# A change to a kernel

A Trainium2 kernel in raw Bass. Each change is traced through the code before it is run; then its result is given, and at the end why.

## The inputs

From the reference program:

~~~python
kernel_name = 'mk_adaln_attn_ffn_d1_seqx_r4_05c4d5'
~~~

The reference program's inputs, by name, type and shape:

~~~text
x: float32 [2, 1024, 256]
cond_1024: float32 [2, 256]
L0_cond_gate_w: float32 [768, 4]
L0_cond_gate_b: float32 [4]
L0_cond_time_w: float32 [256, 8]
L0_cond_time_b: float32 [8]
L0_cond_ew1: float32 [4, 256, 1024]
L0_cond_eb1: float32 [4, 1024]
L0_cond_ew2: float32 [4, 1024, 256]
L0_cond_eb2: float32 [4, 256]
L0_cond_sw1: float32 [256, 1024]
L0_cond_sb1: float32 [1024]
L0_cond_sw2: float32 [1024, 256]
L0_cond_sb2: float32 [256]
L0_attn_w_qkv: float32 [768, 256]
L0_attn_w_proj: float32 [256, 256]
L0_cond2_conv_b: float32 [256]
L0_cond2_Wp: float32 [256, 128]
L0_cond2_bp: float32 [128]
L0_cond2_Ws: float32 [256, 64]
L0_cond2_bs: float32 [64]
L0_cond2_A_log: float32 [64]
L0_cond2_dt_log: float32 [64]
L0_cond2_Wo: float32 [64, 256]
L0_cond2_bo: float32 [256]
L0_ffn_Wr: float32 [256, 8]
L0_ffn_br: float32 [8]
L0_ffn_W1: float32 [8, 256, 1024]
L0_ffn_W2: float32 [8, 1024, 256]
~~~

## The kernel

This version passes the check below. Parts that the changes do not touch are left out, as marked.

~~~python
from contextlib import ExitStack
import concourse.bass as bass
from concourse import mybir
F32 = mybir.dt.float32
F32R = mybir.dt.float32r
BF16 = mybir.dt.bfloat16
I32 = mybir.dt.int32
ALU = mybir.AluOpType
ACT = mybir.ActivationFunctionType
AX = mybir.AxisListType.X
P = 128
NB, L, C = 2, 1024, 256
CK = C // P
T = NB * L
LT = L // P
TT = T // P
FF = 1024
FC = FF // P
NE, TOPK = 4, 2
# ... lines 20 to 26 left out
N = 64
RE = 8
ROW = C + 2
NO_TOKEN = 2.0 * T
TILES = (T - RE) // P + RE
# ... lines 32 to 40 left out
def layer_kernel(nc, a, out):
    with ExitStack() as ctx:
        def sem(name):
            return ctx.enter_context(nc.semaphore(name))
# ... lines 45 to 48 left out
        def sb(name, shape, dt, at=None):
            size = 1
            for s in shape[1:]:
                size *= s
            size *= 2 if dt == BF16 else 4
            if at is None:
                at = cursor
            off = at[0]
            at[0] = off + -(-size // 32) * 32
            assert at[0] <= base + ARENA, (name, at[0] - base - ARENA)
            return nc.alloc_sbuf_tensor_at(name, shape, dt, offset=off)
        ident = sb("ident", [P, P], F32)
        x_tm = sb("x_tm", [P, TT, C], F32)
        v_tm = sb("v_tm", [P, TT, C], F32)
        projT = sb("projT", [P, CK, C], F32)
        cond_col = sb("cond_col", [P, CK, NB], F32)
# ... lines 65 to 67 left out
        time_bias = sb("time_bias", [NB, 2 * NE], F32)
        eb2_col = sb("eb2_col", [P, CK, NE], F32)
        sb2_col = sb("sb2_col", [P, CK], F32)
        b1_col = sb("b1_col", [P, STEPS * FC], F32)
        convb_col = sb("convb_col", [P, CK], F32)
        bp_b = sb("bp_b", [P, 1], F32)
        bp_c = sb("bp_c", [P, 1], F32)
# ... lines 75 to 82 stand in the diff
        region_mask = sb("region_mask", [P, LT, 3], F32)
        tri = sb("tri", [P, P], F32)
# ... lines 85 to 88 left out
        iota_tile = sb("iota_tile", [P, TILES], F32)
        pick_row = sb("pick_row", [NB, NB, P], F32)
        reg_sum = sb("reg_sum", [P, CK, NB, 3], F32)
        gate_in = sb("gate_in", [P, 3, CK, NB], F32)
        sil = sb("sil", [P, 3, CK, NB], F32)
        gs = sb("gs", [NB, 12, 8], F32)
# ... lines 95 to 100 left out
        decay = sb("decay", [P, 7], F32)
# ... lines 102 to 104 left out
        tile_i = sb("tile_i", [P, TILES], I32)
        stage = cursor[0]
# ... lines 107 to 114 stand in the diff
        w1l = [sb(f"w1l_{i}", [P, CK, P], F32R, at) for i in range(4)]
        w2h = [sb(f"w2h_{i}", [P, C], F32R, at) for i in range(4)]
# ... lines 117 to 120 left out
        y_hi = sb("y_hi", [P, CK, L], F32R, at)
        y_lo = sb("y_lo", [P, CK, L], F32R, at)
# ... lines 123 to 127 left out
        at = [after_qk]
        vn_tm = sb("vn_tm", [P, TT, C], F32, at)
        parts = [sb(f"parts_{i}", [P, 3, L], BF16, at) for i in range(2)]
# ... lines 131 to 134 left out
        pexp = [sb(f"pexp_{i}", [P, HG, L], F32, [stage + i * 16384]) for i in range(2)]
        at = [after_parts]
        q_stack = [sb(f"q_stack_{i}", [TERMS * D, HG, L], BF16, at) for i in range(2)]
        k_stack = [sb(f"k_stack_{i}", [TERMS * D, HG, L], BF16, at) for i in range(2)]
# ... lines 139 to 151 left out
        at = [stage]
# ... lines 153 to 155 left out
        gate_e = sb("gate_e", [P, L], F32, at)
# ... lines 157 to 164 left out
        tl = sb("tl", [P, TILES, RE], F32, at)
        tf = sb("tf", [P, TILES], F32, at)
        sl = sb("sl", [P, TT], F32, at)
        under_route = -(-(at[0] - top) // WE)
        at = [stage]
# ... lines 170 to 179 left out
        def bank(i):
            return psum[:, i, :]
        parts_d = nc.dram_tensor("parts_d", [NB, 4, 3, P, L], BF16).ap()
        sorted_d = nc.dram_tensor("sorted_d", [TILES * P, ROW], F32).ap()
        x2_d = nc.dram_tensor("x2_d", [T, C], F32).ap()
        out_rows = out.rearrange("b l c -> (b l) c")
        x_in = [sem(f"x_in{b}") for b in range(NB)]
# ... lines 187 to 198 stand in the diff
        gate_step = sem("gate_step")
        gate_rows_made = sem("gate_rows_made")
        gate_wide = sem("gate_wide")
        experts_known = sem("experts_known")
# ... lines 203 to 249 left out
        decay_step = sem("decay_step")
        decay_step2 = sem("decay_step2")
        decay_e = sem("decay_e")
# ... lines 253 to 290 left out
            shape[axis] = n
            return v.to_broadcast(shape)
# ... lines 293 to 302 stand in the diff
            for b in range(NB):
                sp.dma_start(x_tm[:, b * LT:(b + 1) * LT, :],
                             a["x"][b].rearrange("(i p) c -> p i c", p=P)).then_inc(x_in[b], 16)
            sp.dma_start(qkv_raw[:], a["w_qkv"].rearrange("(r p) c -> p r c", p=P)).then_inc(wproj_in, 16)
            sp.dma_start(proj_raw[:], a["w_proj"].rearrange("(r p) c -> p r c", p=P)).then_inc(wproj_in, 16)
            chosen = {}
            def load_pair(s, i, k):
                n = 4 * s + 2 * i + k
                after(sp, w_split, 2 * n - 2)
# ... lines 312 to 318 left out
                sp.dma_start(raw1[k][:], w1.rearrange("(k p) f -> p k f", p=P)[:, :, bass.ds(f0, 2 * P)])\
                    .then_inc(raw_in[k], 16)
                sp.dma_start(raw2[k][:], w2.rearrange("(f p) c -> p f c", p=P)[:, bass.ds(f0 // P, 2), :])\
# ... lines 322 to 329 stand in the diff
                                 wide(empty_row[:], 1, TILES)).then_inc(empty_filled, 16)
                    for s1 in range(1, STEPS):
                        src = a["sb1"]
                        if s1 % 3:
                            b, k = s1 // 3, s1 % 3 - 1
                            chosen[s1] = sp.value_load(expert_i[0:1, b, k:k + 1], min_val=0, max_val=NE - 1)
                            src = a["eb1"][bass.ds(chosen[s1], 1), :].rearrange("e f -> (e f)")
                        sp.dma_start(b1_col[:, s1 * FC:(s1 + 1) * FC], col(src),
                                     allow_slow_non_contiguous=True).then_inc(b1_in, 16)
# ... lines 339 to 341 left out
            for b in range(NB):
                for k in range(4):
                    u = 4 * b + k
                    sp.wait_ge(part3, 2 * u + 2)
                    sp.dma_start(parts_d[b, k].rearrange("s p n -> p s n"), parts[u % 2][:])\
                        .then_inc(parts_out[u % 2], 16)
            def load_stacks(g):
                b, hg = g // (H // HG), g % (H // HG)
                cq = hg // 2
                r = slice(HG * D * (hg % 2), HG * D * (hg % 2) + HG * D)
                if g >= 2:
                    sp.wait_ge(scored, HG * LT * (g - 1))
                for kk, (stack, order) in enumerate(((q_stack, Q_PART), (k_stack, K_PART))):
                    if g < 2 or hg % 2 == 0:
                        u = 4 * b + cq + 2 * kk
                        sp.wait_ge(parts_out[u % 2], 16 * (u // 2 + 1))
# ... lines 358 to 361 left out
            def load_expert(e):
                at_e = w_all[:, RE - 1 - e, :]
                sp.dma_start(at_e[:, 0:CK * FF].rearrange("p (k f) -> p k f", k=CK),
                             a["W1"][e].rearrange("(k p) f -> p k f", p=P)).then_inc(expert_in[e], 16)
                sp.dma_start(at_e[:, CK * FF:].rearrange("p (f c) -> p f c", f=FC),
# ... lines 367 to 372 left out
            for b in range(NB):
                sp.wait_ge(x2_done, (b + 1) * LT // 2)
                sp.dma_start(x2_d[b * L:(b + 1) * L, :].rearrange("(i p) c -> p i c", p=P),
                             x_tm[:, b * LT:(b + 1) * LT, :]).then_inc(x2_stored, 16)
            sp.wait_ge(proj_made, TT // 2)
            sp.wait_ge(ctxT_out, TT // 2)
            for e in range(spare, RE - under_route):
                load_expert(e)
            sp.wait_ge(slots_done, 2)
            sp.wait_ge(x3_turned, TT // 2)
            for e in range(RE - under_route, RE):
                load_expert(e)
            sp.wait_ge(scattered, 16 * TT)
            def load_tile(s, i):
                if not isinstance(s, int) or s >= 2:
# ... lines 388 to 395 stand in the diff
            for i in range(2):
                sp.wait_ge(out_stored[i], 16 * ((TILES + 1 - i) // 2))
            sp.wait_ge(empty_filled, 17)
        @block.gpsimd
        def _(pool):
            steps = [0]
            def link(ins):
                steps[0] += 1
                ins.then_inc(pool_step, 1)
                pool.wait_ge(pool_step, steps[0])
            pool.memset(ident[:], 0.0)
# ... lines 407 to 412 stand in the diff
            pool.affine_select(out=tri[:], in_=tri[:], compare_op=ALU.is_gt, fill=0.0, base=0,
                               pattern=[[1, P]], channel_multiplier=-1)
            pool.affine_select(out=pick_row[:], in_=pick_row[:], compare_op=ALU.not_equal, fill=1.0, base=0,
                               pattern=[[-1, NB], [0, P]], channel_multiplier=1)
            for r, (first, last) in enumerate(REGION):
                link(pool.affine_select(out=region_mask[:, :, r], in_=region_mask[:, :, r],
                                        compare_op=ALU.is_ge, fill=0.0, base=last - 1,
                                        pattern=[[-P, LT]], channel_multiplier=-1))
            for r, (first, last) in enumerate(REGION):
                pool.affine_select(out=region_mask[:, :, r], in_=region_mask[:, :, r],
# ... lines 423 to 428 left out
            pool.iota(iota_tile[:], pattern=[[1, TILES]], base=0, channel_multiplier=0,
# ... lines 430 to 471 left out
            for i in range(TT):
                pool.indirect_dma_start(out=sorted_d[:, :],
                                        out_offset=bass.IndirectOffsetOnAxis(ap=slot_i[:, i:i + 1], axis=0),
                                        in_=x3_tm[:, i, :], in_offset=None,
                                        bounds_check=TILES * P - 1).then_inc(scattered, 16)
# ... lines 477 to 481 left out
            def load_x2(s, i):
# ... lines 483 to 485 left out
                pool.indirect_dma_start(out=x2s[i][:], out_offset=None, in_=x2_d[:, :],
                                        in_offset=bass.IndirectOffsetOnAxis(ap=tok_s[i][:, 0:1], axis=0),
                                        bounds_check=T - 1, oob_is_err=False).then_inc(x2s_in[i], 16)
            def store_tile(s, i):
                pool.wait_ge(fo_out, s + 1)
                pool.sem_inc(pool_passed, 1)
                pool.indirect_dma_start(out=out_rows,
                                        out_offset=bass.IndirectOffsetOnAxis(ap=tok_s[i][:, 0:1], axis=0),
                                        in_=fo[i][:], in_offset=None,
                                        bounds_check=T - 1, oob_is_err=False).then_inc(out_stored[i], 16)
# ... lines 496 to 498 left out
            with pool.Fori(1, TILES - 2, 2) as s:
# ... lines 500 to 503 left out
            load_x2(TILES - 1, 0)
            store_tile(TILES - 2, 1)
            store_tile(TILES - 1, 0)
        @block.scalar
        def _(act):
            for dst, src in ((cond_col[:, 0, :], a["cond"][:, 0:P].rearrange("b p -> p b")),
                             (cond_col[:, 1, :], a["cond"][:, P:C].rearrange("b p -> p b")),
# ... lines 511 to 556 stand in the diff
                    act.wait_ge(hid_made, v + 1)
                    after(act, h_split, v - 3)
                    act.sem_inc(act_passed, 1)
                    act.activation(hid[k % 4][:], bank(k % 4), ACT.Gelu_apprx_tanh,
                                   bias=b1_col[:, bass.ds(4 * q + k // 2, 1)]).then_inc(gelu_done, 1)
# ... lines 562 to 570 left out
            with act.Fori(2, QB) as q:
# ... lines 572 to 574 left out
            with act.Fori(QB, QUADS) as q:
# ... lines 576 to 578 left out
            for b in range(NB):
                r = slice(b * LT, (b + 1) * LT)
# ... lines 581 to 598 left out
            def exps(g):
                for u in range(HG * LT):
# ... lines 601 to 603 left out
                    if j == 0:
                        after(act, av_done, LT * g + mt - 1)
# ... lines 606 to 611 stand in the diff
            for w in range(TT // 2):
                act.wait_ge(ctx_turned, w + 1)
                after(act, proj_made, w - 1)
                act.copy(ctxT[w % 2][:].rearrange("p i k n -> p (i k n)"), bank(w % 2))\
                    .then_inc(ctxT_out, 1)
            for w in range(TT // 2):
# ... lines 618 to 623 stand in the diff
                act.activation(gate_c[:, c], bank(4 + n), ACT.Tanh, bias=bp_c[:, 0:1]).then_inc(tanh_done, 1)
            for n in range(2):
# ... lines 626 to 631 stand in the diff
                act.activation(gate_e[:, c], gate_e[:, c], ACT.Ln, bias=1.0).then_inc(soft_log, 1)
            for w in range(8):
                act.wait_ge(x3T_made, w + 1)
                act.activation(x3T[:, w % 2, 512 * (w // 2):512 * (w // 2) + 512], bank(w % 4), ACT.Identity,
                               bias=bo_col[:, w % 2:w % 2 + 1]).then_inc(x3T_out, 1)
# ... lines 637 to 654 left out
            with act.Fori(1, TILES, 2) as s:
# ... lines 656 to 660 left out
        def _(dve):
            def chain(s):
                n = [0]
                def link(ins, *also):
                    n[0] += 1
                    ins.then_inc(s, 1)
                    dve.wait_ge(s, n[0])
# ... lines 668 to 683 stand in the diff
                    src = src.rearrange("p (k r) -> p k r", k=CK)
# ... lines 685 to 696 stand in the diff
            link(dve.tensor_tensor(gate_in[:, 2], part[1], part[2], ALU.add))
# ... lines 698 to 703 stand in the diff
            link(dve.tensor_scalar(gs[:, 2, 0:NE], gs[:, 1, 0:NE], 1.0, None, ALU.add))
            link(dve.tensor_tensor(gs[:, 3, 0:NE], gs[:, 0, 0:NE], gs[:, 2, 0:NE], ALU.mult))
            link(dve.tensor_tensor(gs[:, 4, 0:NE], gs[:, 3, 0:NE], gs[:, 1, NE:2 * NE], ALU.add))
            link(dve.tensor_reduce(gsc[:, 0:1], gs[:, 4, 0:NE], AX, ALU.max))
            dve.tensor_scalar(gs[:, 5, 0:NE], gs[:, 4, 0:NE], gsc[:, 0:1], None, ALU.subtract)\
                .then_inc(gate_logits, 1)
            dve.wait_ge(gate_exp, 2)
            link(dve.tensor_reduce(gsc[:, 1:2], gs[:, 6, 0:NE], AX, ALU.add))
            link(dve.reciprocal(gsc[:, 2:3], gsc[:, 1:2]))
            link(dve.tensor_scalar(gs[:, 7, 0:NE], gs[:, 6, 0:NE], gsc[:, 2:3], None, ALU.mult))
            for k in range(TOPK):
                left = gs[:, 7 if k == 0 else 10, 0:NE]
                link(dve.tensor_reduce(gsc[:, 3 + k:4 + k], left, AX, ALU.max))
                link(dve.tensor_scalar(gs[:, 11, 0:NE], left, gsc[:, 3 + k:4 + k], None, ALU.is_equal))
                link(stt(gs[:, 11, 0:NE], gs[:, 11, 0:NE], -8.0, iota_e[0:NB, 0:NE], ALU.mult, ALU.add))
                link(dve.tensor_reduce(gsc[:, 5 + k:6 + k], gs[:, 11, 0:NE], AX, ALU.min))
                link(dve.tensor_scalar(gs[:, 8 + k, 0:NE], gs[:, 11, 0:NE], gsc[:, 5 + k:6 + k], None,
                                       ALU.is_equal))
                if k == 0:
                    link(stt(gs[:, 10, 0:NE], gs[:, 8, 0:NE], -2.0, left, ALU.mult, ALU.add))
            link(dve.tensor_scalar(gsc[:, 7:8], gsc[:, 3:4], gsc[:, 4:5], 1e-8, ALU.add, ALU.add))
            link(dve.reciprocal(gsc[:, 8:9], gsc[:, 7:8]))
            link(dve.tensor_scalar(gs[:, 5, 0:2], gsc[:, 3:5], gsc[:, 8:9], None, ALU.mult))
            link(dve.tensor_scalar(gs[:, 5, 2:4], gsc[:, 5:7], 8.0, None, ALU.add))
            link(dve.tensor_scalar(gs[:, 10, 0:NE], gs[:, 8, 0:NE], gs[:, 5, 0:1], None, ALU.mult))
            stt(gs[:, 5, 4:8], gs[:, 9, 0:NE], gs[:, 5, 1:2], gs[:, 10, 0:NE], ALU.mult, ALU.add)\
                .then_inc(gate_rows_made, 1)
            dve.wait_ge(gate_wide, 1)
            link(dve.tensor_copy(picked[:].rearrange("p b n -> p (b n)"), bank(6)[:, 0:16]))
            dve.tensor_copy(expert_i[:], picked[0:1, :, 2:4]).then_inc(experts_known, 1)
            link(dve.memset(scale_col[:], 1.0))
            by_pass = scale_col[:].rearrange("p (b j q) r -> p b j q r", b=NB, j=3)
            for q in range(2):
                for r, left_out in ((0, 2.0), (1, 1.0)):
# ... lines 738 to 743 stand in the diff
            link(dve.tensor_tensor(bias[2], of[0], of[3], ALU.add))
            link(dve.tensor_tensor(bias[0], bias[2], of[1], ALU.add))
            link(dve.tensor_tensor(bias[1], bias[2], of[2], ALU.add))
            link(dve.tensor_tensor(bias[2], bias[0], of[2], ALU.add))
            for b in range(NB):
                link(dve.tensor_tensor(bias_col[:, :, b, :], bias_col[:, :, b, :], wide(sb2_col[:], 2, 3),
                                       ALU.add))
            def split_quad(q):
                for k in range(8):
# ... lines 753 to 757 left out
                    for n, (x0, x1, r) in enumerate(cuts):
                        ins = dve.tensor_scalar(hh[k % 4][:, x0:x1], hid[k % 4][:, x0:x1], w[r], None, ALU.mult)
                    ins.then_inc(h_part, 1)
                    dve.wait_ge(h_part, v + 1)
                    for n, (x0, x1, r) in enumerate(cuts):
                        ins = stt(hl[k % 4][:, x0:x1], hid[k % 4][:, x0:x1], w[r],
                                  hh[k % 4][:, x0:x1].bitcast(F32), ALU.mult, ALU.subtract)
                    ins.then_inc(h_split, 1)
            def y_out(b):
# ... lines 767 to 775 left out
                for n in range(4):
# ... lines 777 to 779 left out
                    for x0, x1, r in CUTS[t]:
                        ins = stt(y_lo[:, c, 512 * t + x0:512 * t + x1], y[:, x0:x1],
# ... lines 782 to 787 stand in the diff
            y_out(0)
            with dve.Fori(QB, QUADS) as q:
                split_quad(q)
            y_out(1)
            link = chain(norm_step)
            for b in range(NB):
                r = slice(b * LT, (b + 1) * LT)
# ... lines 795 to 797 left out
                dve.tensor_scalar(ssum[:, :, 0:2 * H], ssum[:, :, 0:2 * H], 1.0 / D, RMS_EPS, ALU.mult, ALU.add)\
# ... lines 799 to 802 left out
                for n in range(2):
                    qk = qk_tm[:, r, n * C:(n + 1) * C].rearrange("p i (h d) -> p i h d", d=D)
                    dve.tensor_tensor(qk, qk, wide(ssum[:, :, n * H:(n + 1) * H], 3, D), ALU.mult)
                dve.tensor_tensor(vn_tm[:, r, :].rearrange("p i (h d) -> p i h d", d=D),
                                  v_tm[:, r, :].rearrange("p i (h d) -> p i h d", d=D),
                                  wide(ssum[:, :, 2 * H:], 3, D), ALU.mult).then_inc(normed, 1)
# ... lines 809 to 823 left out
            def finish_group(b, hg):
# ... lines 825 to 835 left out
                dve.tensor_tensor(y_tm[:], y[:, :, :, 0:D], wide(y_r[:], 3, D), ALU.mult).then_inc(y_read, 1)
                dve.wait_ge(y_read, g + 1)
                dve.tensor_tensor(y_dot[:], y_tm[:], vn, ALU.mult).then_inc(post_step, 1)
# ... lines 839 to 841 left out
                dve.tensor_tensor(y_dot[:], vn, wide(y_d[:], 3, D), ALU.mult).then_inc(post_step, 1)
# ... lines 843 to 846 left out
            with dve.Fori(1, H // HG) as hg:
                finish_group(0, hg)
            with dve.Fori(0, H // HG) as hg:
                finish_group(1, hg)
            for w in range(TT // 2):
                dve.wait_ge(proj_made, w + 1)
# ... lines 853 to 858 stand in the diff
                    s = slice(b * L, (b + 1) * L)
                    dve.tensor_scalar(convT[:, c, s], x2T[:, c, s], cond_col[:, c, 1:2], convb_col[:, c:c + 1],
                                      ALU.mult, ALU.add).then_inc(conv_part, 1)
                for c in range(CK):
                    dve.wait_ge(conv_part, 2 * b + c + 1)
                    s = slice(b * L + 1, (b + 1) * L)
                    ins = stt(convT[:, c, s], x2T[:, c, b * L:(b + 1) * L - 1], cond_col[:, c, 0:1],
                              convT[:, c, s], ALU.mult, ALU.add)
                ins.then_inc(conv_done, 1)
            dve.wait_ge(decay_e, 2)
            link = chain(decay_step2)
            link(stt(decay[:, 4:6], decay[:, 0:2], 0.0, decay[:, 2:4], ALU.max, ALU.add))
            link(dve.tensor_tensor(decay[:, 6:7], decay[:, 4:5], decay[:, 5:6], ALU.mult))
            link(dve.tensor_scalar(decay[:, 6:7], decay[:, 6:7], -1.0, 1.0, ALU.mult, ALU.add))
            link = chain(seq_step)
            for n in range(2):
                c = slice(512 * n, 512 * n + 512)
                dve.wait_ge(seq_made, 3 * n + 1)
                link(dve.tensor_scalar(gate_b[:, c], bank(n), bp_b[:, 0:1], None, ALU.add))
                stt(gate_e[:, c], gate_b[:, c], -1.0, gate_b[:, c], ALU.mult, ALU.min).then_inc(neg_abs, 1)
                dve.wait_ge(seq_made, 3 * n + 2)
                link(dve.tensor_scalar(seq_u[:, c], bank(2 + n), bs_col[:, 0:1], None, ALU.add))
            for n in range(2):
                c = slice(512 * n, 512 * n + 512)
                dve.wait_ge(soft_log, n + 1)
                link(stt(gate_b[:, c], gate_b[:, c], 0.0, gate_e[:, c], ALU.max, ALU.add))
                link(stt(gate_b[:, c], gate_b[:, c], decay[:, 5:6], seq_u[:, c], ALU.mult, ALU.mult))
            link(dve.tensor_tensor_scan(gate_e[:], decay[:, 6:7].to_broadcast([P, L]), gate_b[:], 0.0,
                                        ALU.mult, ALU.add))
            dve.wait_ge(tanh_done, 2)
            dve.tensor_tensor(gate_e[:], gate_e[:], gate_c[:], ALU.mult).then_inc(state_out, 1)
            link = chain(rstep)
            dve.wait_ge(logits_made, 1)
            dve.tensor_tensor(route[:], bank(7)[:, 0:TT * RE].rearrange("p (i e) -> p i e", e=RE),
                              wide(br_row[:], 1, TT), ALU.add).then_inc(logits_out, 1)
# ... lines 894 to 896 left out
            link(stt(rt[1][:], rt[0][:], -float(RE), wide(iota_e[:], 1, TT), ALU.mult, ALU.add))
# ... lines 898 to 901 left out
            stt(onehot[:], wide(iota_e[:], 1, TT), -float(RE), wide(sl[:], 2, RE), ALU.add, ALU.is_equal)\
# ... lines 903 to 907 left out
            while step < TT:
                src, dst = rt[k], rt[k + 1]
# ... lines 910 to 928 left out
            dve.tensor_scalar(tile_i[:], tf[:], -1.0, float(RE - 1), ALU.mult, ALU.add).then_inc(slots_done, 1)
            def x_tile(s, i):
                dve.wait_ge(xs_turned, s + 1)
                after(dve, fh_made, s - 1)
                dve.tensor_copy(xsT[i][:].rearrange("p k n -> p (k n)"), bank(6)[:, 0:C]).then_inc(xsT_out, 1)
# ... lines 934 to 942 left out
            def o_tile(s, i, n):
# ... lines 944 to 947 left out
                stt(fo[i][:], bank(7)[:, 0:C], prob_s[i][:, 0:1], x2s[i][:], ALU.mult, ALU.add)\
                    .then_inc(fo_out, 1)
            def tile(s, i, n, last=False):
                h_tile(s, i)
                if not last:
                    tail(s + 1, 1 - i, n + i)
                o_tile(s, i, n)
            dve.wait_ge(scattered, 16 * TT)
# ... lines 956 to 964 stand in the diff
                x_tile(2 * m + 4, 0)
            tile(TILES - 2, 1, (TILES - 3) // 2)
# ... lines 967 to 976 stand in the diff
                    pe.wait_ge(lo_out, m - 7)
                for n in range(4):
                    if m < 8:
                        c, i = m % 2, 4 * (m // 2) + n
                        src = x_tm[:, i, c * P:(c + 1) * P]
                    elif m < 10:
                        src = qkv_raw[:, n, (m - 8) * P:(m - 7) * P]
                    else:
                        c, r = n // 2, n % 2
# ... lines 986 to 1011 stand in the diff
                return ins
            def up(b, v, k):
                j, t = k // 2, k % 2
                u = v // 2 if isinstance(v, int) else None
# ... lines 1016 to 1024 stand in the diff
                j, t = k // 2, k % 2
                pe.wait_ge(h_split, v + 1)
                for c in range(CK):
                    s = slice(c * P, (c + 1) * P)
                    ins = three(bank(4 + 2 * t + c), (w2h[j][:, s], w2l[j][:, s]), (hh[k % 4][:], hl[k % 4][:]),
# ... lines 1030 to 1039 left out
                up(b, 8 * (q + 1) + k, k)
            for b in range(NB):
# ... lines 1042 to 1051 stand in the diff
                quad(b, q0 + QB - 1, last=True)
                pe.wait_ge(y_split, 4 * b + 4)
                pe.wait_ge(lo_out, 11)
                pe.wait_ge(gelu_done, (b + 1) * 8 * QB)
                for i in range(LT):
                    if i >= 2:
                        pe.wait_ge(qkv_out, b * LT + i - 1)
                    s = slice(i * P, (i + 1) * P)
                    for c in range(CK):
                        three(bank(2 * i % 4), (y_hi[:, c, s], y_lo[:, c, s]),
                              (wq_h[:, c, 0:2 * C], wq_l[:, c, 0:2 * C]), c == 0, c == CK - 1)
                    for c in range(CK):
                        ins = three(bank((2 * i + 1) % 4)[:, 0:C], (y_hi[:, c, s], y_lo[:, c, s]),
# ... lines 1065 to 1154 left out
            for w in range(TT // 2):
                pe.wait_ge(x2_done, 2 * (w // 2) + 2)
                after(pe, x2T_out, w - 3)
                for n in range(4):
# ... lines 1159 to 1164 stand in the diff
                for k, (w, src) in enumerate(((wp_sb[:, :, 0:N], convT), (ws_sb[:], x2T),
                                              (wp_sb[:, :, N:2 * N], convT))):
                    for c in range(CK):
                        for b in range(NB):
                            s = slice(b * L + 512 * n, b * L + 512 * n + 512)
                            ins = pe.matmul(psum[half[b], 2 * k + n, :], w[:, c, :], src[:, c, s],
                                            start=(c == 0), stop=(c == CK - 1))
                    ins.then_inc(seq_made, 1)
            pe.wait_ge(state_out, 1)
# ... lines 1174 to 1180 stand in the diff
                for c in range(CK):
                    ins = pe.matmul(bank(7)[:, i * RE:(i + 1) * RE], x3T[:, c, i * P:(i + 1) * P], wr_sb[:, c, :],
# ... lines 1183 to 1234 left out
            def tile(s, i, n, up=True, turn=True):
                turn_h(s, i)
                if up:
                    expert_up(s + 1, 1 - i)
                expert_down(s, i)
                if turn:
                    turn_x(s + 2, i, n)
# ... lines 1242 to 1274 left out
~~~

## The check

Each version is built for the chip and then run in the instruction-level simulator with its race detector on. The run must end, and the outputs must be finite and agree with the reference within bounds. A version can fail by a data race, a semaphore race, a deadlock, NaN or inf, wrong values, a read of memory that it has not written, or a refusal by the build. The simulator fills memory that was never written with NaN and refuses most reads of bytes that still belong to an earlier tile.

## Change 1, to the kernel above

~~~diff
--- before.py
+++ after.py
@@ -75,8 +75,7 @@
         bs_col = sb("bs_col", [P, 1], F32)
         wp_sb = sb("wp_sb", [P, CK, 2 * N], F32)
         ws_sb = sb("ws_sb", [P, CK, N], F32)
-        wo_sb = sb("wo_sb", [P, C], F32)
-        bo_row = sb("bo_row", [P, C], F32)
+        wo_sb = sb("wo_sb", [P, NB, C], F32)
         bo_col = sb("bo_col", [P, CK], F32)
         wr_sb = sb("wr_sb", [P, CK, RE], F32)
         br_row = sb("br_row", [P, RE], F32)
@@ -107,8 +106,8 @@
         at = [stage]
         qk_tm = sb("qk_tm", [P, TT, 2 * C], F32, at)
         after_qk = at[0]
-        x_hi = sb("x_hi", [P, CK, T], F32R, at)
-        x_lo = sb("x_lo", [P, CK, T], F32R, at)
+        x_hi = [sb(f"x_hi{b}", [P, CK, L], F32R, at) for b in range(NB)]
+        x_lo = [sb(f"x_lo{b}", [P, CK, L], F32R, at) for b in range(NB)]
         raw1 = [sb(f"raw1_{i}", [P, CK, 2 * P], F32, at) for i in range(2)]
         raw2 = [sb(f"raw2_{i}", [P, 2, C], F32, at) for i in range(2)]
         w1h = [sb(f"w1h_{i}", [P, CK, P], F32R, at) for i in range(4)]
@@ -187,12 +186,16 @@
         const_in = sem("const_in")
         wproj_in = sem("wproj_in")
         b1_in = sem("b1_in")
+        bias_in = sem("bias_in")
+        late_in = sem("late_in")
+        wo_base = sem("wo_base")
         consts_made = sem("consts_made")
         pool_step = sem("pool_step")
         setup_filled = sem("setup_filled")
         hi_out = sem("hi_out")
         lo_out = sem("lo_out")
         region_sums = sem("region_sums")
+        sums_out = sem("sums_out")
         gate_in_made = sem("gate_in_made")
         gate_logits = sem("gate_logits")
         gate_exp = sem("gate_exp")
@@ -293,10 +296,20 @@
         def after(eng, s, value):
             if not isinstance(value, int) or value > 0:
                 eng.wait_ge(s, value)
-        CONSTS = 28
-        row = lambda ap: ap.rearrange("(a n) -> a n", a=1)
+        CONSTS = 6
         col = lambda ap: ap.rearrange("(k p) -> p k", p=P)
         half = [slice(N * b, N * b + N) for b in range(NB)]
+        one = lambda ap: ap.rearrange("(n a) -> n a", a=1)
+        late_consts = [(convb_col[:], col(a["conv_b"])), (bo_col[:], col(a["bo"])),
+                       (wp_sb[:], a["Wp"].rearrange("(k p) n -> p k n", p=P)),
+                       (ws_sb[:], a["Ws"].rearrange("(k p) n -> p k n", p=P)),
+                       (wr_sb[:], a["Wr"].rearrange("(k p) e -> p k e", p=P)),
+                       (br_row[:], a["br"].partition_broadcast(P))]
+        for b in range(NB):
+            late_consts += [(wo_sb[half[b], b, :], a["Wo"]), (bp_b[half[b], :], one(a["bp"][0:N])),
+                            (bp_c[half[b], :], one(a["bp"][N:2 * N])), (bs_col[half[b], :], one(a["bs"])),
+                            (decay[half[b], 0:1], one(a["A_log"])), (decay[half[b], 1:2], one(a["dt_log"]))]
+        LATE = len(late_consts)
         block = ctx.enter_context(nc.Block())
         @block.sync
         def _(sp):
@@ -322,8 +335,15 @@
                     .then_inc(raw_in[k], 16)
             sp.dma_start(b1_col[:, 0:FC], col(a["sb1"]),
                          allow_slow_non_contiguous=True).then_inc(b1_in, 16)
+            for dst, src in ((eb2_col[:, 0, :], a["eb2"][:, 0:P].rearrange("e p -> p e")),
+                             (eb2_col[:, 1, :], a["eb2"][:, P:C].rearrange("e p -> p e")),
+                             (sb2_col[:], col(a["sb2"]))):
+                sp.dma_start(dst, src, allow_slow_non_contiguous=True).then_inc(bias_in, 16)
             for s in range(STEPS):
                 if s == 1:
+                    sp.wait_ge(wo_base, 1)
+                    for dst, src in late_consts:
+                        sp.dma_start(dst, src, allow_slow_non_contiguous=True).then_inc(late_in, 16)
                     sp.wait_ge(experts_known, 1)
                     sp.wait_ge(empty_filled, 1)
                     sp.dma_start(sorted_d.rearrange("(s p) c -> p s c", p=P),
@@ -388,8 +408,9 @@
                     sp.wait_ge(xs_turned, s - 1)
                     sp.wait_ge(tail_read, s - 1)
                 sp.dma_start(xs[i][:], sorted_d[bass.ds(s * P, P), :]).then_inc(xs_in[i], 16)
-            load_tile(0, 0)
-            with sp.Fori(1, TILES - 1, 2) as s:
+            for s in range(3):
+                load_tile(s, s % 2)
+            with sp.Fori(3, TILES - 1, 2) as s:
                 load_tile(s, 1)
                 load_tile(s + 1, 0)
             sp.wait_ge(x2_stored, 16 * NB)
@@ -407,6 +428,7 @@
             pool.memset(ones[:], 1.0)
             pool.memset(tri[:], 1.0)
             pool.memset(region_mask[:], 1.0)
+            pool.memset(wo_sb[:], 0.0).then_inc(wo_base, 1)
             link(pool.memset(pick_row[:], 0.0))
             pool.affine_select(out=ident[:], in_=ident[:], compare_op=ALU.not_equal, fill=1.0, base=0,
                                pattern=[[-1, P]], channel_multiplier=1)
@@ -511,46 +533,25 @@
                              (gate_rows[:], a["gate_w"].rearrange("(r p) e -> p r e", p=P)),
                              (time_rows[:], a["time_w"].rearrange("(r p) e -> p r e", p=P)),
                              (gate_bias[:], a["gate_b"].partition_broadcast(NB)),
-                             (time_bias[:], a["time_b"].partition_broadcast(NB)),
-                             (eb2_col[:, 0, :], a["eb2"][:, 0:P].rearrange("e p -> p e")),
-                             (eb2_col[:, 1, :], a["eb2"][:, P:C].rearrange("e p -> p e")),
-                             (sb2_col[:], col(a["sb2"])),
-                             (convb_col[:], col(a["conv_b"])),
-                             (bo_col[:], col(a["bo"])),
-                             (bo_row[:], a["bo"].partition_broadcast(P)),
-                             (wp_sb[:], a["Wp"].rearrange("(k p) n -> p k n", p=P)),
-                             (ws_sb[:], a["Ws"].rearrange("(k p) n -> p k n", p=P)),
-                             (wr_sb[:], a["Wr"].rearrange("(k p) e -> p k e", p=P)),
-                             (br_row[:], a["br"].partition_broadcast(P))):
+                             (time_bias[:], a["time_b"].partition_broadcast(NB))):
                 act.dma_start(dst, src, allow_slow_non_contiguous=True).then_inc(const_in, 16)
-            for b in range(NB):
-                h = half[b]
-                one = lambda ap: ap.rearrange("(n a) -> n a", a=1)
-                for dst, src in ((wo_sb[h, :], a["Wo"]), (bp_b[h, :], one(a["bp"][0:N])),
-                                 (bp_c[h, :], one(a["bp"][N:2 * N])), (bs_col[h, :], one(a["bs"])),
-                                 (decay[h, 0:1], one(a["A_log"])), (decay[h, 1:2], one(a["dt_log"]))):
-                    act.dma_start(dst, src, allow_slow_non_contiguous=True).then_inc(const_in, 16)
             def hi_parts(m):
                 act.wait_ge(setup_filled, m + 1)
                 b, src = m % 8, bank(m % 8)
                 if m < 8:
-                    dst = x_hi[:, m % 2, 512 * (m // 2):512 * (m // 2) + 512]
+                    dst = x_hi[m // 4][:, m % 2, 512 * (m // 2 % 2):512 * (m // 2 % 2) + 512]
                 elif m < 10:
                     dst = wq_h[:, m - 8, 0:512]
                 else:
                     src = src.rearrange("p (k r) -> p k r", k=CK)
                     dst = wq_h[:, :, 512:768] if m == 10 else projT[:]
                 act.copy(dst, src).then_inc(hi_out, 1)
+            act.wait_ge(const_in, 16 * CONSTS)
+            act.activation(sil[:, 0], cond_col[:], ACT.Exp, scale=-1.0).then_inc(gate_exp, 1)
             for m in range(12):
                 hi_parts(m)
-            act.wait_ge(const_in, 16 * CONSTS)
-            act.activation(sil[:, 0], cond_col[:], ACT.Exp, scale=-1.0).then_inc(gate_exp, 1)
-            act.wait_ge(decay_step, 2)
-            act.activation(decay[:, 2:4], decay[:, 2:4], ACT.Exp).then_inc(decay_e, 1)
             act.wait_ge(gate_logits, 2)
             act.activation(gs[:, 6, 0:NE], gs[:, 5, 0:NE], ACT.Exp).then_inc(gate_exp, 1)
-            act.wait_ge(decay_e, 1)
-            act.activation(decay[:, 2:4], decay[:, 2:4], ACT.Ln, bias=1.0).then_inc(decay_e, 1)
             def gelu_quad(q):
                 for k in range(8):
                     v = 8 * q + k
@@ -606,6 +607,8 @@
                     act.activation(pexp[mt % 2][:, j, :].rearrange("p (h n) -> p h n", h=2),
                                    psum[:, 2 * r:2 * r + 2, :], ACT.Exp, scale=D ** -0.5)\
                         .then_inc(exp_done, 1)
+            act.wait_ge(decay_step, 2)
+            act.activation(decay[:, 2:4], decay[:, 2:4], ACT.Exp).then_inc(decay_e, 1)
             exps(0)
             with act.Fori(1, GROUPS) as g:
                 exps(g)
@@ -618,6 +621,7 @@
                 act.wait_ge(x2_turned, w + 1)
                 act.copy(x2T[:, w % 2, 512 * (w // 2):512 * (w // 2) + 512], bank(4 + w % 4))\
                     .then_inc(x2T_out, 1)
+            act.wait_ge(late_in, 16 * LATE)
             for n in range(2):
                 c = slice(512 * n, 512 * n + 512)
                 act.wait_ge(seq_made, 3 * n + 3)
@@ -626,6 +630,8 @@
                 c = slice(512 * n, 512 * n + 512)
                 act.wait_ge(neg_abs, n + 1)
                 act.activation(gate_e[:, c], gate_e[:, c], ACT.Exp).then_inc(soft_exp, 1)
+            act.wait_ge(decay_e, 1)
+            act.activation(decay[:, 2:4], decay[:, 2:4], ACT.Ln, bias=1.0).then_inc(decay_e, 1)
             for n in range(2):
                 c = slice(512 * n, 512 * n + 512)
                 act.wait_ge(soft_exp, n + 1)
@@ -668,16 +674,12 @@
                 return link
             def stt(out, in0, scalar, in1, op0, op1):
                 return dve.scalar_tensor_tensor(out=out, in0=in0, scalar=scalar, in1=in1, op0=op0, op1=op1)
-            dve.wait_ge(const_in, 16 * CONSTS)
-            dve.tensor_scalar(decay[:, 2:4], decay[:, 0:2], -1.0, None, ALU.mult).then_inc(decay_step, 1)
-            dve.wait_ge(decay_step, 1)
-            dve.tensor_tensor(decay[:, 2:4], decay[:, 2:4], decay[:, 0:2], ALU.min).then_inc(decay_step, 1)
-            for m in range(11):
+            def lo_part(m):
                 dve.wait_ge(hi_out, m + 1)
                 src = bank(m % 8)
                 if m < 8:
-                    c = slice(512 * (m // 2), 512 * (m // 2) + 512)
-                    dst, hi = x_lo[:, m % 2, c], x_hi[:, m % 2, c]
+                    c = slice(512 * (m // 2 % 2), 512 * (m // 2 % 2) + 512)
+                    dst, hi = x_lo[m // 4][:, m % 2, c], x_hi[m // 4][:, m % 2, c]
                 elif m < 10:
                     dst, hi = wq_l[:, m - 8, 0:512], wq_h[:, m - 8, 0:512]
                 else:
@@ -685,12 +687,16 @@
                     dst, hi = wq_l[:, :, 512:768], wq_h[:, :, 512:768]
                 dve.tensor_tensor(dst, src, hi.bitcast(F32), ALU.subtract).then_inc(lo_out, 1)
             link = chain(gate_step)
+            for m in range(4):
+                lo_part(m)
             dve.wait_ge(gate_exp, 1)
             link(dve.tensor_scalar(sil[:, 1], sil[:, 0], 1.0, None, ALU.add))
             link(dve.reciprocal(sil[:, 0], sil[:, 1]))
             link(dve.tensor_tensor(sil[:, 2], sil[:, 0], cond_col[:], ALU.mult))
-            dve.wait_ge(region_sums, 1)
-            link(dve.tensor_copy(reg_sum[:], bank(4)[:, 0:12].rearrange("p (k b r) -> p k b r", k=CK, b=NB)))
+            dve.wait_ge(region_sums, 2)
+            dve.tensor_copy(reg_sum[:], bank(7)[:, 0:12].rearrange("p (b k r) -> p k b r", k=CK, b=NB))\
+                .then_inc(sums_out, 1)
+            dve.wait_ge(sums_out, 1)
             part = [reg_sum[:, :, :, r] for r in range(3)]
             link(dve.tensor_tensor(gate_in[:, 1], part[0], part[2], ALU.add))
             link(dve.tensor_tensor(gate_in[:, 0], gate_in[:, 1], part[1], ALU.add))
@@ -698,6 +704,8 @@
             link(dve.tensor_scalar(gate_in[:, 0], gate_in[:, 0], 1.0 / L, None, ALU.mult))
             dve.tensor_scalar(gate_in[:, 1:3], gate_in[:, 1:3], 1.0 / (L - L3), None, ALU.mult)\
                 .then_inc(gate_in_made, 1)
+            for m in range(4, 11):
+                lo_part(m)
             dve.wait_ge(gate_logits, 1)
             link(dve.tensor_tensor(gs[:, 0, 0:NE], bank(5)[0:NB, 0:NE], gate_bias[:], ALU.add))
             link(dve.tensor_tensor(gs[:, 1, :], bank(5)[0:NB, 8:16], time_bias[:], ALU.add))
@@ -738,6 +746,7 @@
                     stt(by_pass[:, :, 1:3, q, r], picked[:, :, 2:4], left_out, picked[:, :, 0:2],
                         ALU.not_equal, ALU.mult)
                 dve.tensor_copy(by_pass[:, :, 1:3, q, 2], picked[:, :, 0:2])
+            dve.wait_ge(bias_in, 16 * 3)
             link(dve.tensor_tensor(eb2w[:], wide(eb2_col[:], 2, NB), wide(picked[:, :, 4:8], 1, CK), ALU.mult))
             of = [eb2w[:, :, :, e] for e in range(NE)]
             bias = [bias_col[:, :, :, r] for r in range(3)]
@@ -782,6 +791,10 @@
                                   bias_col[:, c, b, r:r + 1],
                                   y_hi[:, c, 512 * t + x0:512 * t + x1].bitcast(F32), ALU.add, ALU.subtract)
                     ins.then_inc(y_split, 1)
+            dve.wait_ge(late_in, 16 * LATE)
+            dve.tensor_scalar(decay[:, 2:4], decay[:, 0:2], -1.0, None, ALU.mult).then_inc(decay_step, 1)
+            dve.wait_ge(decay_step, 1)
+            dve.tensor_tensor(decay[:, 2:4], decay[:, 2:4], decay[:, 0:2], ALU.min).then_inc(decay_step, 1)
             split_quad(0)
             with dve.Fori(1, QB) as q:
                 split_quad(q)
@@ -853,6 +866,7 @@
                 two = x_tm[:, 2 * w:2 * w + 2, :]
                 dve.tensor_tensor(two, bank(2 + w % 2).rearrange("p (i c) -> p i c", i=2), two, ALU.add)\
                     .then_inc(x2_done, 1)
+            dve.wait_ge(late_in, 16 * LATE)
             for b in range(NB):
                 dve.wait_ge(x2T_out, 4 * b + 4)
                 for c in range(CK):
@@ -956,9 +970,10 @@
             x_tile(0, 0)
             x_tile(1, 1)
             tail(0, 0, 0)
-            tile(0, 0, 0)
-            x_tile(2, 0)
-            with dve.Fori(0, (TILES - 3) // 2) as m:
+            for s in range(3):
+                tile(s, s % 2, s // 2)
+                x_tile(s + 2, s % 2)
+            with dve.Fori(1, (TILES - 3) // 2) as m:
                 tile(2 * m + 1, 1, m)
                 x_tile(2 * m + 3, 1)
                 tile(2 * m + 2, 0, m + 1)
@@ -967,10 +982,20 @@
             tile(TILES - 1, 0, (TILES - 1) // 2, last=True)
         @block.tensor
         def _(pe):
+            def region_sum(b):
+                for c in range(CK):
+                    o = bank(7)[:, (b * CK + c) * 3:(b * CK + c) * 3 + 3]
+                    for i in range(LT):
+                        ins = pe.matmul(o, x_tm[:, b * LT + i, c * P:(c + 1) * P], region_mask[:, i, :],
+                                        start=(i == 0), stop=(i == LT - 1))
+                ins.then_inc(region_sums, 1)
             pe.wait_ge(consts_made, 1)
             for m in range(12):
                 if m == 0 or m == 4:
                     pe.wait_ge(x_in[m // 4], 16)
+                    region_sum(m // 4)
+                if m == 7:
+                    pe.wait_ge(sums_out, 1)
                 if m == 8:
                     pe.wait_ge(wproj_in, 32)
                 if m >= 8:
@@ -986,26 +1011,15 @@
                         src = (qkv_raw[:, 4 + r, :] if m == 10 else proj_raw[:, r, :])[:, c * P:(c + 1) * P]
                     ins = pe.transpose(bank(m % 8)[:, n * P:(n + 1) * P], src, ident[:])
                 ins.then_inc(setup_filled, 1)
-            pe.wait_ge(lo_out, 8)
-            for c in range(CK):
-                for b in range(NB):
-                    o = bank(4)[:, (c * NB + b) * 3:(c * NB + b) * 3 + 3]
-                    for i in range(LT):
-                        ins = pe.matmul(o, x_tm[:, b * LT + i, c * P:(c + 1) * P], region_mask[:, i, :],
-                                        start=(i == 0), stop=(i == LT - 1))
-            ins.then_inc(region_sums, 1)
             pe.wait_ge(gate_in_made, 1)
             pe.wait_ge(const_in, 16 * CONSTS)
+            pe.wait_ge(lo_out, 6)
             for c in range(CK):
                 pe.matmul(bank(5)[0:NB, 8:16], sil[:, 2, c, :], time_rows[:, c, :], start=(c == 0), stop=(c == CK - 1))
             for n in range(3 * CK):
                 ins = pe.matmul(bank(5)[0:NB, 0:NE], gate_in[:, n // CK, n % CK, :], gate_rows[:, n, :],
                                 start=(n == 0), stop=(n == 3 * CK - 1))
             ins.then_inc(gate_logits, 1)
-            pe.wait_ge(gate_rows_made, 1)
-            for b in range(NB):
-                ins = pe.matmul(bank(6)[:, 8 * b:8 * b + 8], pick_row[:, b, :], gs[:, 5, :], start=True, stop=True)
-            ins.then_inc(gate_wide, 1)
             def three(o, w, x, first, last):
                 for n, (i, j) in enumerate(((0, 0), (0, 1), (1, 0))):
                     ins = pe.matmul(o, w[i], x[j], start=first and n == 0, stop=last and n == 2)
@@ -1016,9 +1030,10 @@
                 if t == 0:
                     pe.wait_ge(w_split, 4 * (v - k) // 8 + j + 1 if u is not None else (v - k) // 2 + j + 1)
                 after(pe, gelu_done, v - 3)
-                s = slice(b * L + 512 * t, b * L + 512 * t + 512)
+                s = slice(512 * t, 512 * t + 512)
                 for c in range(CK):
-                    ins = three(bank(k % 4), (w1h[j][:, c, :], w1l[j][:, c, :]), (x_hi[:, c, s], x_lo[:, c, s]),
+                    ins = three(bank(k % 4), (w1h[j][:, c, :], w1l[j][:, c, :]),
+                                (x_hi[b][:, c, s], x_lo[b][:, c, s]),
                                 c == 0, c == CK - 1)
                 ins.then_inc(hid_made, 1)
             def down(b, v, k, first, last):
@@ -1042,10 +1057,20 @@
                 q0 = b * QB
                 if b:
                     pe.wait_ge(qkv_out, b * LT)
+                else:
+                    pe.wait_ge(lo_out, 11)
+                    pe.wait_ge(hi_out, 12)
                 up(b, 8 * q0, 0)
                 up(b, 8 * q0 + 1, 1)
                 if b:
                     pe.wait_ge(y_split, 4 * b)
+                else:
+                    pe.wait_ge(gate_rows_made, 1)
+                    for n in range(NB):
+                        ins = pe.matmul(bank(6)[:, 8 * n:8 * n + 8], pick_row[:, n, :], gs[:, 5, :],
+                                        start=True, stop=True)
+                    ins.then_inc(gate_wide, 1)
+                    pe.wait_ge(experts_known, 1)
                 quad(b, q0, first=True)
                 with pe.Fori(q0 + 1, q0 + QB - 1) as q:
                     quad(b, q)
@@ -1159,6 +1184,7 @@
                     ins = pe.transpose(bank(4 + w % 4)[:, n * P:(n + 1) * P],
                                        x_tm[:, 4 * (w // 2) + n, (w % 2) * P:(w % 2 + 1) * P], ident[:])
                 ins.then_inc(x2_turned, 1)
+            pe.wait_ge(late_in, 16 * LATE)
             pe.wait_ge(conv_done, NB)
             pe.wait_ge(x2T_out, TT // 2)
             for n in range(2):
@@ -1174,7 +1200,7 @@
             for w in range(8):
                 b, n, c = w // 4, w // 2 % 2, w % 2
                 after(pe, x3T_out, w - 3)
-                pe.matmul(bank(w % 4), wo_sb[half[b], c * P:(c + 1) * P], gate_e[half[b], 512 * n:512 * n + 512],
+                pe.matmul(bank(w % 4), wo_sb[:, b, c * P:(c + 1) * P], gate_e[:, 512 * n:512 * n + 512],
                           start=True, stop=True).then_inc(x3T_made, 1)
             pe.wait_ge(x3T_out, 8)
             for i in range(TT):
~~~

### Trace

1. Hunks in order.
- 75: `bo_row` goes, and `wo_sb` becomes [P, NB, C].
- 107: `x_hi`/`x_lo` split into one tensor per batch.
- 187: semaphores `bias_in`, `late_in`, `wo_base`, `sums_out`.
- 293: CONSTS 28 to 6, and a list `late_consts`.
- 322: sync queue loads `eb2_col`/`sb2_col` (`bias_in`), then the late list at s == 1.
- 388: `load_tile` peeled to three.
- 407: Pool memset of `wo_sb`.
- 511: ScalarE loses those DMAs, moves the `sil` Exp ahead of `hi_parts`, and drops both `decay` activations.
- 606/618/626: `decay` Exp before `exps(0)`, a `late_in` wait, `decay` Ln after the `gate_e` Exps.
- 668 to 698: VectorE `lo_part` split 4 + 7, region sums from bank 7.
- 738/782/853: VectorE waits, `decay` start moved.
- 956: tile loop peeled.
- 967 to 1042: TensorE region sums per batch in bank 7, gate matmuls moved after two `up` calls.
- 1159/1174: `late_in` wait, and full 128-row `wo_sb` matmul.

2. Space and counts. Old `wo_sb` + `bo_row` is 1024 + 1024 bytes per partition; the new `wo_sb` is 2*256*4 = 2048. `x_hi` was 2*2048*4 = 16384, now 2 * 8192. There is no growth. The constants left on ScalarE are two `cond_col`, `gate_rows`, `time_rows`, `gate_bias`, `time_bias`: 6, matching. The late list is 6 + 2*6 = 18, so each wait is for 288, the full total. `bias_in` gets 3 DMAs and VectorE waits 48, also the total. Partial DMA increments cannot satisfy a full total, as the Trainium skill's DMA page explains for the 16 engine increments.

3. `wo_sb` content. Pool's memset increments `wo_base`; the sync queue waits `wo_base` 1 before writing `wo_sb[half[b], b, :]`. Rows outside half b stay zero, and `gate_e` is written on all 128 partitions before `state_out`. So zero times a finite value leaves the sum as before. TensorE waits `late_in` 288 first. Values hold.

4. Region sums in bank 7. At m = 0 batch 0 writes columns 0..5, at m = 4 batch 1 writes 6..11. Each group closes before the next starts, and nothing later accumulates. VectorE waits `region_sums` 2, copies with "(b k r)", increments `sums_out`; TensorE waits `sums_out` 1 before m = 7 reuses bank 7. Can this block? VectorE needs `hi_out` 4 and `gate_exp` 1 before it; ScalarE issues the `sil` Exp first, needing only `const_in` 96, which it issued itself. TensorE has passed m = 0..3 without waiting on VectorE. It flows.

5. m = 8..11 wait `lo_out` 1..4, supplied by the first four `lo_part` calls. The gate matmul uses bank 5, last read by `lo_part(5)`, and waits `lo_out` 6. `hi_parts(5)` precedes it by `hi_out`. Closed by `pe.wait_ge(lo_out, 6)`.

6. First `up` calls. They write banks 0 and 1 after `lo_out` 11 and `hi_out` 12, so every setup read is finished. `x_hi[b][:, c, s]` with s = 512*t: m = 0..3 fill batch 0 at offsets 0, 0, 512, 512 and m = 4..7 fill batch 1. Addresses agree.
Then bank 6 is written after `gate_rows_made`; VectorE reads it, then increments `experts_known`; TensorE waits for that before `quad` reaches banks 4..7. The Exp of `gs` on ScalarE comes before any Gelu, so it is not behind `hid_made`.

7. Does the sync queue reach s == 1? Step 0 pairs n = 0..3 wait `w_split` up to 2*3-2 = 4. There are four `w1h` slots, so four splits need no freed slot. The splitting engine's code is left out. `up` needs `w_split` 1. Afterwards the late list starts, then `experts_known` 1. VectorE waits `late_in` only after producing `experts_known`; no cycle appears in printed lines.

8. Tile peel. TILES = 2040//128 + 8 = 23. Loads: 0, 1, 2, then s = 3, 5, ..., 21 giving 3..22. VectorE: tiles 0, 1, 2 with `x_tile` 2, 3, 4; then m = 1..9 gives tiles 3..20 with `x_tile` 5..22; tile 21 and 22 follow. `n` is 0, 0, 1 as before. Same sequence.

9. The `decay` chain. VectorE makes `decay_step` 1 and 2 before `split_quad(0)`, after `late_in` 288. ScalarE waits `decay_step` 2 before `exps(0)`, runs Exp, and `decay_e` becomes 1. The second increment is the Ln. Where does it stand now? On ScalarE the order is: `late_in` 288; two Tanh activations after `seq_made` 3 and 6; then for n = 0 `act.wait_ge(neg_abs, n + 1)`, Exp; n = 1 the same with 2; then `act.wait_ge(decay_e, 1)` and the Ln with `then_inc(decay_e, 1)`.

10. Who increments `neg_abs`? VectorE, in `stt(gate_e[:, c], gate_b[:, c], -1.0, ...).then_inc(neg_abs, 1)`. What precedes that line on VectorE? After the convolution loop come `dve.wait_ge(decay_e, 2)`, the `decay_step2` chain, and only then the `for n in range(2)` loop holding `neg_abs`. The hunk at 853 ends before that wait and the next VectorE hunk is at 956, so it was not moved.
Values: VectorE stands at `decay_e` >= 2 with `decay_e` = 1. ScalarE stands at `neg_abs` >= 1 with `neg_abs` = 0. Each engine's stream passes its waits in program order. ScalarE cannot reach the Ln, and VectorE cannot reach the `neg_abs` producer. In the version before, the Ln ran in the setup phase, far ahead of this wait.

11. Could another increment rescue it? The printed lines give `decay_e` only the Exp and the Ln, and `neg_abs` only the `stt`. TensorE can finish its six `seq_made` increments, then waits `state_out` 1, which VectorE produces after the same block. Nothing breaks the cycle.

12. Other `late_in` readers: VectorE waits before `convb_col`, TensorE before `wp_sb`, ScalarE before `bp_c`. `br_row` on VectorE comes after its wait, and `bo_col` on ScalarE after its own. No unwritten read shows up.

13. Weighing: data placement, banks and counts close. The cycle of step 10 is met on every schedule, at the sequence gate, and no earlier fault was found in the printed lines. The forecast is a hang with VectorE waiting on `decay_e` and ScalarE on `neg_abs`.

Verdict before the run: it deadlocks (chance of passing: 2 in 100).

### Result

The version deadlocked.

~~~text
DeadlockException: Deadlock detected!
simulate(): machine quiescent with 55 timeline(s) still parked — deadlock:
  core 0 I-1621: parked on SemWait { wait: SyncWait { sync_type: semaphore, id: 175, ant_name: Some("neg_abs"), wait_mode: sem_ge_imm, wait_value: Some(1), wait_reg: None }, receive_overhead_ns: 8 }
  core 0 I-2372: parked on SemWait { wait: SyncWait { sync_type: semaphore, id: 174, ant_name: Some("decay_e"), wait_mode: sem_ge_imm, wait_value: Some(2), wait_reg: None }, receive_overhead_ns: 7 }
[cut]
~~~

## Trying a fix

Step 10 found this cycle: I-1621 is ScalarE parked on `neg_abs` >= 1, I-2372 is VectorE parked on `decay_e` >= 2. VectorE must produce `neg_abs` before waiting for the Ln; moving its wait keeps ScalarE's Exp activations ahead of its Ln ones.

~~~diff
--- before.py
+++ after.py
@@ -880,9 +880,4 @@
                               convT[:, c, s], ALU.mult, ALU.add)
                 ins.then_inc(conv_done, 1)
-            dve.wait_ge(decay_e, 2)
-            link = chain(decay_step2)
-            link(stt(decay[:, 4:6], decay[:, 0:2], 0.0, decay[:, 2:4], ALU.max, ALU.add))
-            link(dve.tensor_tensor(decay[:, 6:7], decay[:, 4:5], decay[:, 5:6], ALU.mult))
-            link(dve.tensor_scalar(decay[:, 6:7], decay[:, 6:7], -1.0, 1.0, ALU.mult, ALU.add))
             link = chain(seq_step)
             for n in range(2):
@@ -893,4 +888,9 @@
                 dve.wait_ge(seq_made, 3 * n + 2)
                 link(dve.tensor_scalar(seq_u[:, c], bank(2 + n), bs_col[:, 0:1], None, ALU.add))
+            dve.wait_ge(decay_e, 2)
+            decay_link = chain(decay_step2)
+            decay_link(stt(decay[:, 4:6], decay[:, 0:2], 0.0, decay[:, 2:4], ALU.max, ALU.add))
+            decay_link(dve.tensor_tensor(decay[:, 6:7], decay[:, 4:5], decay[:, 5:6], ALU.mult))
+            decay_link(dve.tensor_scalar(decay[:, 6:7], decay[:, 6:7], -1.0, 1.0, ALU.mult, ALU.add))
             for n in range(2):
                 c = slice(512 * n, 512 * n + 512)
~~~

Both `neg_abs` increments now precede the wait for `decay_e` 2, so ScalarE can finish its Exps and reach the Ln. `decay[:, 5:6]` and `decay[:, 6:7]` are first read after the moved chain. The name `decay_link` leaves the running count of `seq_step` intact. No count or space changes. The remaining risk is a fault later than the hang, in the `wo_sb` matmul or the peeled tiles, whose left-out lines cannot be checked. Chance of passing: 88 in 100.

The patched version passed the check.

The run confirms that the patched version ends and agrees with the reference; it was not run on a chip. The patch cures the fault and gives up no part of the change. The Ln could also go ahead of ScalarE's `gate_e` Exps, so the cause's "must" holds only for keeping Exps before Lns. The forecast's "first read after the moved chain" is false: the chain itself reads `decay[:, 5:6]` and `decay[:, 6:7]`.

## Why change 1 failed

The deciding rule comes from the code: each stream stops at its waits in program order, and no other printed line raises these semaphores. Before the change the Ln stood in ScalarE's setup, right after the `gs` Exp, ahead of any `neg_abs` wait. The Trainium skill's page on debugging hangs lists unsatisfiable semaphore waits as a cause, so a chip would hang too; that was not run.

The trace in hindsight. The trace's forecast was right. Step 10 decided it, by putting the `neg_abs` producer behind `dve.wait_ge(decay_e, 2)`, and step 9 supplied the new ScalarE order; both hold. Step 1 is too broad where it says that the gate matmuls moved after two `up` calls: only the `pick_row` matmuls that raise `gate_wide` did, and those that raise `gate_logits` still come first.

The recount gives 6 early and 18 late constants, a late total of 288, 23 tiles, and tiles 3 to 20 for m = 1 to 9.

Step 7 rested partly on left-out lines for the weight splits; the failing run got past them to the sequence gate, which settles the doubt for progress. Step 11 was limited to printed lines, and the message bears it out. The trace named no second fault, and the patched version showed none.

To carry over. When a semaphore increment moves later in one engine's stream, list the waits it now stands behind and check that none of their producers depends on that same increment, either through a wait ahead of it on its own engine or through a chain of waits on other engines.
